# Two graph layers: weighted neighbour sums, dense updates and row normalization

A Trainium2 kernel in raw Bass, and a series of changes to it. Each change is traced through the code, then its result is given.

The kernel alternates an edge phase and a dense phase, once per layer. The edge phase walks windows of 512 edges: the Pool engine gathers rows by index, the other engines form weighted messages and sum those with equal targets, and the Pool engine scatter-adds the sums into `agg[n]`, which SP clears beforehand. The dense phase walks `NCH` chunks of 1024 rows through six slots (`S = 6`): loads, products on the Tensor engine, an L2 scaling with a residual add, and a normalization in place in `y[s]`, which `store` copies out. Each engine runs its own step list, where a step with offset `behind` handles chunk `k - behind` in turn `k`. Semaphores that count windows or chunks, or DMA completions in sixteens, order the engines.

## The inputs

The reference program's inputs, by name, type and shape:

~~~text
x: float32 [100000, 64]
src: int32 [50000]
dst: int32 [50000]
edge_weight: float32 [50000]
L0_gnn_W1: float32 [64, 64]
L0_gnn_W2: float32 [64, 64]
L0_gnn_b1: float32 [1, 64]
L0_gnn_b2: float32 [1, 64]
L1_gnn_W1p: float32 [64, 64]
L1_gnn_b1p: float32 [64]
L1_gnn_W2p: float32 [64, 64]
L1_gnn_b2p: float32 [64]
L1_gnn_W1u: float32 [128, 64]
L1_gnn_b1u: float32 [64]
L1_gnn_W2u: float32 [64, 64]
L1_gnn_b2u: float32 [64]
~~~

## The kernel

This version passes the check below. Parts that the changes do not touch are left out, as marked.

~~~python
import numpy as np
import concourse.bass as bass
from concourse import mybir
from contextlib import ExitStack
F32 = mybir.dt.float32
BF16 = mybir.dt.bfloat16
I32 = mybir.dt.int32
ALU = mybir.AluOpType
ACT = mybir.ActivationFunctionType
AX_X = mybir.AxisListType.X
P = 128
D = 64
WT = 4
WE = WT * P
G = 8
CR = P * G
FW = G * D
GH = G // 2
L2_EPS = 1e-12
LN_EPS = 1e-5
SLOPE = 0.2
AHEAD = 16
# ... lines 23 to 28 left out
    def wait(self, sem, k):
        if self.j is not None:
            self.eng.wait_ge(sem, self.count[k])
        elif k >= 0:
            self.eng.wait_ge(sem, k + 1)
    def wait_slot(self, sems, k, times, since=0):
        n = (k - since) // self.per + 1
        if self.j is not None:
            self.eng.wait_ge(sems[k % self.per], self.lap[n, times])
        elif n > 0:
            self.eng.wait_ge(sems[k % self.per], n * times)
    def at(self, k, size):
        return k * size if self.j is None else self.eng.snap(self.j * (self.per * size) + k * size)
def run_turns(eng, per, first, start, turns, last, body, counts=(), laps=()):
    for k in range(first, start):
        body(Turns(eng, per), k)
    with eng.Fori(0, turns) as j:
        t = Turns(eng, per, j, counts, laps)
        for k in range(start, start + per):
            body(t, k)
    for k in range(start + turns * per, last + 1):
        body(Turns(eng, per), k)
def gnn_kernel(nc, x, src, dst, edge_weight, w1a, w2a, b1a, b2a, w1p, b1p, w2p, b2p, w1u, b1u, w2u, b2u, out):
    N = x.shape[0]
    E = src.shape[0]
    EC = E // P
    ER = E - EC * P
    NWIN = 2 * -(-E // (2 * WE))
    TILES = NWIN * WT
    assert TILES > EC
    NCH = -(-N // CR)
    TAIL = N - (NCH - 1) * CR
    TG = next(g for g in range(G, 0, -1) if TAIL % g == 0 and TAIL // g <= P)
    TP = TAIL // TG
    TRASH = N + 1
    AROWS = P * -(-(TRASH + WE) // P)
    EXTRA = next(p for p in range(P, 0, -1) if (AROWS - N) % p == 0)
    ZC = AROWS // P * D
    ZPARTS = next(z for z in range(20, 200) if ZC % z == 0)
    x1 = nc.dram_tensor("x1", (N, D), F32, kind="Internal").ap()
    agg = [nc.dram_tensor(f"agg{n}", (AROWS, D), F32, kind="Internal").ap() for n in range(2)]
    ctx = ExitStack()
    with ctx:
        def sb(name, shape, dt=F32, c=ctx):
            return c.enter_context(nc.sbuf_tensor(name, shape, dt))
        def pb(name, c):
            return c.enter_context(nc.psum_tensor(name, [P, 512], F32))
        def sem(name, c=ctx):
            return c.enter_context(nc.semaphore(name))
# ... lines 78 to 95 left out
        NB = NB0 + NB1 + NB2
# ... lines 97 to 99 left out
        bias = sb("bias", [P, NB], BF16)
        bias0, bias1, bias2 = bias[:, 0:NB0], bias[:, NB0:NB0 + NB1], bias[:, NB0 + NB1:NB]
        zeros = sb("zeros", [P, max(ZC // ZPARTS, FW)])
        loaded = sem("loaded")
        prepared = sem("prepared")
        made = sem("made")
        weights_in = sem("weights_in")
        chain = sem("chain")
        split_done = sem("split_done")
        zeroed0 = [sem(f"zeroed0_{s}") for s in range(2)]
        zeroed1 = sem("zeroed1")
        zeros_made = sem("zeros_made")
        table_loads, weight_loads = [], []
        for t, s in ((gather_idx[0], src), (scatter_raw[0], dst), (ew, edge_weight), (gather_idx[1], dst), (scatter_raw[1], src)):
            table_loads.append((t[:, 0:EC], s[0:EC * P].rearrange("(p t) -> p t", p=P)))
            if ER:
                table_loads.append((t[0:ER, EC:EC + 1], s[EC * P:E].rearrange("(p t) -> p t", t=1)))
        for t, w in ((wp1, w1p), (wp2, w2p), (wu2, w2u)):
            weight_loads += [(t[0:D, 0:D], w), (t[D:2 * D, D:2 * D], w)]
        weight_loads += [(wz[0:D, 0:D], w1a), (wz[D:2 * D, D:2 * D], w2a),
# ... lines 120 to 128 left out
        N_TABLES, N_WEIGHTS = 16 * len(table_loads), 16 * len(weight_loads)
        with nc.Block() as block:
            @block.vector
            def _(dve):
                dve.memset(zeros[:, :], 0.0).then_inc(zeros_made, 1)
                for t, pad in ((gather_idx[0], 0), (gather_idx[1], 0), (scatter_raw[0], N), (scatter_raw[1], N)):
                    dve.memset(t[:, EC:TILES], pad)
                dve.memset(ew[:, EC:TILES], 0.0).then_inc(prepared, 1)
                dve.memset(ones3[:, :], 0.0).then_inc(prepared, 1)
                dve.wait_ge(prepared, 2)
                dve.memset(ones3[0:3, :], 1.0)
                dve.wait_ge(made, 4)
                dve.tensor_copy(trash[:, :], trash_i[:, :])
                dve.tensor_copy(earlier_b[:, :], earlier[:, :])
                dve.wait_ge(loaded, N_TABLES)
                for n in range(2):
                    dve.tensor_copy(sw[n][:, :, 0:WT], scatter_raw[n][:, :].rearrange("p (k b) -> p k b", b=WT))
                    dve.tensor_copy(sw[n][:, :, WT:2 * WT], ew[:, :].rearrange("p (k b) -> p k b", b=WT))
            @block.gpsimd
            def _(pool):
                pool.memset(ident[:, :], 0.0).then_inc(made, 1)
                pool.memset(earlier[:, :], 1.0).then_inc(made, 1)
                pool.wait_ge(made, 2)
                pool.affine_select(out=ident[:, :], in_=ident[:, :], compare_op=ALU.not_equal, fill=1.0, base=0,
                                   pattern=[[-1, P]], channel_multiplier=1)
                pool.affine_select(out=earlier[:, :], in_=earlier[:, :], compare_op=ALU.is_gt, fill=0.0, base=0,
                                   pattern=[[-1, P]], channel_multiplier=1).then_inc(made, 1)
                pool.iota(trash_i[:, :], pattern=[[P, WT]], base=TRASH, channel_multiplier=1).then_inc(made, 1)
            @block.sync
            def _(sp):
                sp.wait_ge(prepared, 1)
                for to, of in table_loads:
                    sp.dma_start(to, of).then_inc(loaded, 16)
                sp.wait_ge(loaded, N_TABLES)
        def edge_phase(n, table_in, table_out):
            c = ExitStack()
            with c:
# ... lines 166 to 168 left out
                PRE = min(AHEAD, NWIN - 4) if n == 0 else 0
# ... lines 170 to 172 left out
                START = PRE + 2 if PRE else 4
# ... lines 174 to 213 left out
                with nc.Block() as block:
                    @block.sync
                    def _(sp):
                        def body(t, k):
                            s = k % 2
                            at = t.at(k, 1)
                            if k >= PRE:
                                at4 = t.at(k, WT)
                                t.wait_slot(gathered, k - 2, 16 * WT, PRE)
                                sp.dma_start(idx[s][:, :], gather_idx[n][:, bass.ds(at4, WT)]).then_inc(idx_in[s], 16)
                            t.wait(indexed, k - 2)
                            sp.dma_start(win[s][:, :], sw[n][:, bass.ds(at, 1), :].rearrange("p o b -> p (o b)")
                                         ).then_inc(win_in[s], 16)
                        for k in range(2):
                            body(Turns(sp, 2), k)
                        if n == 0:
                            sp.wait_ge(zeros_made, 1)
                            cleared = agg[0].rearrange("(p r) f -> p (r f)", p=P)
                            for z in range(ZPARTS):
                                cut = slice(z * ZC // ZPARTS, (z + 1) * ZC // ZPARTS)
                                if z >= 2:
                                    sp.wait_ge(zeroed0[z % 2], 16 * (z // 2))
                                sp.dma_start(cleared[:, cut], zeros[:, 0:ZC // ZPARTS]).then_inc(zeroed0[z % 2], 16)
                        run_turns(sp, 2, 2, START, (NWIN - START) // 2, NWIN - 1, body, range(START - 2, START),
                                  (((START - PRE) // 2, 16 * WT),))
                        if n == 0:
                            sp.wait_ge(prepared, 3)
                            for to, of in weight_loads:
                                sp.dma_start(to, of).then_inc(weights_in, 16)
                            sp.wait_ge(split_done, 1)
                            for r in range(3):
                                sp.dma_start(bias[r:r + 1, :], bparts[0:1, r, :]).then_inc(weights_in, 16)
                            sp.wait_ge(weights_in, N_WEIGHTS + 48)
                    @block.gpsimd
                    def _(pool):
                        def body(t, k):
                            s = k % 2
                            if PRE <= k < NWIN or t.j is not None:
                                t.wait_slot(idx_in, k, 16, PRE)
                                t.wait(multiplied if n == 0 else turned, k - 2)
                                pool.sem_inc(passed, 1)
                                for b in range(WT):
                                    pool.indirect_dma_start(
                                        out=xg[s][:, b, :], out_offset=None, in_=table_in[:, :],
                                        in_offset=bass.IndirectOffsetOnAxis(ap=idx[s][:, b:b + 1], axis=0),
                                    ).then_inc(gathered[s], 16)
                            if k >= 2:
                                if k == 2 and n == 0 and t.j is None:
                                    for z in range(2):
                                        pool.wait_ge(zeroed0[z], 16 * len(range(z, ZPARTS, 2)))
                                t.wait(copied, k - 2)
                                t.wait(indexed, k - 2)
                                t.wait_slot(scattered, k - 3, 16 * WT)
                                pool.sem_inc(passed, 1)
                                for b in range(WT):
                                    pool.indirect_dma_start(
                                        out=table_out[:, :],
                                        out_offset=bass.IndirectOffsetOnAxis(ap=sidx[s][:, b:b + 1], axis=0),
                                        in_=ms[s][:, b, :], in_offset=None, compute_op=ALU.add,
                                    ).then_inc(scattered[s], 16)
                        for k in range(PRE):
                            for b in range(WT):
                                at = k * WT + b
                                pool.indirect_dma_start(
                                    out=xg_pre[:, k, b, :], out_offset=None, in_=table_in[:, :],
                                    in_offset=bass.IndirectOffsetOnAxis(ap=gather_idx[n][:, at:at + 1], axis=0),
                                ).then_inc(gathered_pre[k // 4], 16)
                        run_turns(pool, 2, 2 if PRE else 0, START, (NWIN - START) // 2, NWIN + 1, body,
                                  range(START - 2, START),
                                  (((START - PRE) // 2 + 1, 16), (START // 2 - 1, 16 * WT), (START // 2, 16 * WT)))
                        for s in range(2):
                            pool.wait_ge(scattered[s], 16 * WT * (NWIN // 2))
                    @block.tensor
                    def _(pe):
                        def spread_rows(t, k):
                            t.wait_slot(win_in, k, 16)
                            t.wait(rows_in, k - 2)
                            for b in range(WT):
                                last = pe.transpose(rowp[k % 2][:, b * P:(b + 1) * P],
                                                    win[k % 2][:, b:b + 1].to_broadcast([P, P]), ident[:, :])
                            last.then_inc(rows_up, 1)
                        def transpose_neighbours(t, k):
                            s = k % 2
                            t.wait_slot(gathered, k, 16 * WT)
                            t.wait(gelu1, k - 2)
                            for q in range(2):
                                last = pe.transpose(ffn[s][:, q * P:(q + 1) * P],
                                                    xg[s][:, 2 * q:2 * q + 2, :].rearrange("p a f -> p (a f)"), ident[:, :])
                            last.then_inc(turned, 1)
                        def first_product(t, k):
                            s = k % 2
# ... lines 305 to 307 left out
                        def second_product(t, k):
# ... lines 309 to 312 left out
                            for q in range(2):
                                last = pe.matmul(ffo[s][:, q * P:(q + 1) * P], g1[s][:, q, :], wp2[:, :],
                                                 start=False, stop=(q == 1))
                            last.then_inc(mixed2, 1)
                        def add_equal(t, k):
                            s = k % 2
# ... lines 319 to 346 left out
                    def _(act):
                        if n == 1:
                            act.activation(g1[0][:, 0, 0:1], ident[:, 0:1], ACT.Gelu).then_inc(preset, 1)
                            act.wait_ge(preset, 1)
                        def rows_to_sbuf(t, k):
                            t.wait(rows_up, k)
                            t.wait(compared, k - 2)
                            act.activation(rows[k % 2][:, :], rowp[k % 2][:, :], ACT.Copy).then_inc(rows_in, 1)
                        def neighbours_to_sbuf(t, k):
                            s = k % 2
                            t.wait(turned, k)
                            act.activation(nt_s[s][:, :, :].rearrange("p a f -> p (a f)"), ffn[s][:, 0:256],
                                           ACT.Copy).then_inc(turned_in, 1)
                        def first_gelu(t, k):
                            s = k % 2
                            t.wait(mixed, k)
                            act.activation(g1[s][:, :, :].rearrange("p a f -> p (a f)"), ffn[s][:, 256:512],
                                           ACT.Gelu, bias=bp1[:, 0:1]).then_inc(gelu1, 1)
                        def second_gelu(t, k):
                            s = k % 2
                            t.wait(mixed2, k)
                            t.wait(multiplied, k - 2)
                            act.activation(g2[s][:, :, :].rearrange("p a f -> p (a f)"), ffo[s][:, 0:WT * D],
                                           ACT.Gelu).then_inc(gelu2, 1)
                        def sums_to_sbuf(t, k):
                            t.wait(totalled, k)
                            t.wait_slot(scattered, k - 2, 16 * WT)
                            act.activation(ms[k % 2][:, :, :],
                                           sums[k % 2][:, 0:WT * (D + 1)].rearrange("p (a f) -> p a f", a=WT)[:, :, 0:D],
                                           ACT.Copy).then_inc(copied, 1)
                        def body(t, k):
                            here, last = t.j is not None or k < NWIN, t.j is not None or k > 0
                            if here and n == 1:
                                neighbours_to_sbuf(t, k)
                            if here:
                                rows_to_sbuf(t, k)
                            if here and n == 1:
                                first_gelu(t, k)
                            if last:
                                sums_to_sbuf(t, k - 1)
                            if here and n == 1:
                                second_gelu(t, k)
                        run_turns(act, 2, 0, START, (NWIN - START) // 2, NWIN, body, range(START - 3, START + 2),
                                  ((START // 2 - 1, 16 * WT), (START // 2, 16 * WT)))
                    @block.vector
                    def _(dve):
# ... lines 393 to 415 left out
                        def compare(t, k):
# ... lines 417 to 429 left out
                            lower = earlier_b[:, :].rearrange("p (o e) -> p o e", o=1).to_broadcast([P, WT, P])
                            dve.tensor_tensor(masked[:, :, :], own, lower, ALU.mult).then_inc(masked_in, 1)
                            t.wait(masked_in, k)
                            dve.tensor_reduce(before[s][:, :], masked[:, :, :], AX_X, ALU.add).then_inc(counted, 1)
                        def message(t, k):
                            s = k % 2
                            if n == 0:
                                if k < PRE:
                                    dve.wait_ge(gathered_pre[k // 4], 16 * WT * min(4, PRE - k // 4 * 4))
                                    of = xg_pre[:, k, :, :]
                                else:
                                    t.wait_slot(gathered, k, 16 * WT, PRE)
                                    of = xg[s][:, :, :]
                            else:
# ... lines 444 to 447 left out
                            wb = win[s][:, WT:2 * WT].rearrange("p (b o) -> p b o", o=1).to_broadcast([P, WT, D])
                            dve.tensor_tensor(m[:, :, :], of, wb, ALU.mult).then_inc(multiplied, 1)
                            cut = [part[s][q][:, :, 0:D] for q in range(3)]
                            t.wait(multiplied, k)
                            t.wait(summed, k - 2)
                            dve.tensor_copy(cut[0], m[:, :, :]).then_inc(part0, 1)
                            t.wait(part0, k)
                            dve.tensor_tensor(m[:, :, :], m[:, :, :], cut[0], ALU.subtract).then_inc(rest1, 1)
                            t.wait(rest1, k)
                            dve.tensor_copy(cut[1], m[:, :, :]).then_inc(part1, 1)
                            t.wait(part1, k)
                            dve.tensor_tensor(cut[2], m[:, :, :], cut[1], ALU.subtract).then_inc(messaged, 1)
                        def index(t, k):
                            s = k % 2
# ... lines 462 to 467 left out
                            dve.scalar_tensor_tensor(out=shift[s][:, :], in0=before[s][:, :], scalar=0.0, in1=shift[s][:, :],
                                                     op0=ALU.is_equal, op1=ALU.mult).then_inc(gated, 1)
                            t.wait(gated, k)
                            t.wait_slot(scattered, k - 2, 16 * WT)
# ... lines 472 to 483 left out
                                  ((START // 2 - 1, 16 * WT), (START // 2, 16 * WT), (START // 2 + 1, 16 * WT),
                                   (START // 2 + 1, 16), ((START - PRE) // 2 + 1, 16 * WT)))
                        if n == 0:
                            prepare_weights()
        def dense_phase(n):
            x_in, table_out = (x, x1) if n == 0 else (x1, out)
            c = ExitStack()
            with c:
                S = 6
                GF = 3
                GA = 4 - n
                sums_of = agg[n][0:N, :]
                pair = [sb(f"pair{n}_{s}", [P, G, 2, D], F32, c) for s in range(S)]
                xs = [sb(f"xs{n}_{s}", [P, G, D], F32, c)[:, :, :] if n == 0 else pair[s][:, :, 0, :] for s in range(S)]
                y = [sb(f"y{n}_{s}", [P, G, D], F32, c) for s in range(S)]
                small = {q: [sb(f"{q}{n}_{s}", [P, G], F32, c) for s in range(S)]
                         for q in ("ssq", "inv", "mean", "var", "rstd")}
                mhalf = sb(f"mhalf{n}", [P, G], F32, c)
                sq_a, sq_b = (sb(f"sq_{q}{n}", [P, G, D], F32, c) for q in "ab")
                turned_s = [[sb(f"turned_s{n}_{s}_{h}", [P, GH * P], F32, c) for h in range(2)] for s in range(2)]
                turned_p = [pb(f"turned_p{n}_{h}", c) for h in range(2)]
                if n == 0:
                    relu = [sb(f"relu_{h}", [P, GH, 2 * D], F32, c) for h in range(2)]
                    zp = [c.enter_context(nc.psum_tensor(f"zp{h}", [P, GH, 256], F32)) for h in range(2)]
# ... lines 508 to 510 left out
                    out_p = [pb(f"out_p{s}", c) for s in range(2)]
                loads = [sem(f"loads{n}_{s}") for s in range(S)]
                stores = [sem(f"stores{n}_{s}") for s in range(S)]
                mhalf_in = sem(f"mhalf_in{n}")
                passed = sem(f"passed_d{n}")
                two = lambda name: [sem(f"{name}{n}_{h}") for h in range(2)]
                turned = two("turned_d")
                turned_in = two("turned_in_d")
                (squared, ssq_in, ssq_ready, inv_ready, scaled, added, added_dve, mean_in, centred, squared2, var_in, var_ready,
                 rstd_ready, normed, normed_act) = (sem(f"{q}{n}") for q in (
                     "squared", "ssq_in", "ssq_ready", "inv_ready", "scaled", "added", "added_dve", "mean_in", "centred", "squared2",
                     "var_in", "var_ready", "rstd_ready", "normed", "normed_act"))
                if n == 0:
                    product = sem("product")
                    z_up, relu_in, half_added, y_half = two("z_up"), two("relu_in"), two("half_added"), two("y_half")
                    y_made = y_half[1]
                else:
                    hid_up = two("hid_up")
                    hid_in = sem("hid_in")
                    out_up = sem("out_up")
                    y_made = sem("y_made")
                START = S + 1
                TURNS = (NCH - START - 4) // S
                def run_steps(eng, steps, counts, laps):
                    def body(t, k):
                        for what, behind in steps:
                            if t.j is not None or 0 <= k - behind < NCH:
                                what(t, k - behind)
                    run_turns(eng, S, min(b for _, b in steps), START, TURNS, NCH - 1 + max(b for _, b in steps), body,
                              counts, laps)
                def wide(t, first=0):
                    return t[:, first:G].rearrange("p (g o) -> p g o", o=1).to_broadcast([P, G - first, D])
                def flat(t):
                    return t.rearrange("p g f -> p (g f)")
                with nc.Block() as block:
                    @block.sync
                    def _(sp):
                        def rows_of(table, t, k):
                            at = t.at(k, CR)
                            if t.j is None and k == NCH - 1:
                                return table[at:at + TAIL, :].rearrange("(p g) f -> p g f", g=TG), TP, TG
                            return table[bass.ds(at, CR), :].rearrange("(p g) f -> p g f", g=G), P, G
                        def load(t, k):
                            s = k % S
                            xr, p, g = rows_of(x_in, t, k)
                            ar, p, g = rows_of(sums_of, t, k)
                            t.wait(added, k - S)
                            t.wait(added_dve, k - S)
                            for h in range(2):
                                t.wait(turned[h], k - S)
                            sp.dma_start(xs[s][0:p, 0:g, :], xr).then_inc(loads[s], 16)
                            sp.dma_start(pair[s][0:p, 0:g, 1, :], ar).then_inc(loads[s], 16)
                        def store(t, k):
                            s = k % S
                            to, p, g = rows_of(table_out, t, k)
                            t.wait(normed, k)
                            t.wait(normed_act, k)
                            sp.dma_start(to, y[s][0:p, 0:g, :]).then_inc(stores[s], 16)
                        def clear(t, k):
                            to, p, g = rows_of(agg[1], t, k)
                            sp.dma_start(to, zeros[0:p, 0:g * D].rearrange("p (g f) -> p g f", g=g)).then_inc(zeroed1, 16)
                        if n == 0:
                            sp.dma_start(agg[1][N:AROWS, :].rearrange("(p r) f -> p (r f)", p=EXTRA),
                                         zeros[0:EXTRA, 0:(AROWS - N) // EXTRA * D]).then_inc(zeroed1, 16)
                        run_steps(sp, ((load, -3), (store, 5)) + (((clear, 0),) if n == 0 else ()), range(START - 5, START + S + 3 - S), ())
                        for s in range(S):
                            sp.wait_ge(stores[s], 16 * len(range(s, NCH, S)))
                        if n == 0:
                            sp.wait_ge(zeroed1, 16 * (NCH + 1))
                    @block.gpsimd
                    def _(pool):
                        pool.memset(mhalf[:, :], -0.5).then_inc(mhalf_in, 1)
                        pool.wait_ge(mhalf_in, 1)
                        def add(t, k):
                            s = k % S
                            t.wait(scaled, k)
                            pool.tensor_tensor(y[s][:, GF:G, :], y[s][:, GF:G, :], xs[s][:, GF:G, :], ALU.add).then_inc(added, 1)
                        def multiply(t, k):
                            s = k % S
                            t.wait_slot(loads, k, 32)
                            for h in range(2):
                                t.wait(turned[h], k - S)
                            pool.tensor_tensor(pair[s][:, :, 0, :], xs[s], pair[s][:, :, 1, :], ALU.mult
                                               ).then_inc(product, 1)
                        def inverse_norm(t, k):
                            t.wait(ssq_ready, k)
                            pool.tensor_tensor(small["inv"][k % S][:, :], small["ssq"][k % S][:, :], mhalf[:, :], ALU.pow
                                               ).then_inc(inv_ready, 1)
                        def inverse_deviation(t, k):
                            t.wait(var_ready, k)
                            pool.tensor_tensor(small["rstd"][k % S][:, :], small["var"][k % S][:, :], mhalf[:, :], ALU.pow
                                               ).then_inc(rstd_ready, 1)
                        if n == 0:
                            run_steps(pool, ((add, 3), (inverse_norm, 2), (multiply, -2), (inverse_deviation, 4)),
                                      range(START - 4, START + S), ((2, 32), (3, 32)))
                        else:
                            run_steps(pool, ((inverse_norm, 2), (inverse_deviation, 4), (add, 2)),
                                      range(START - 4, START + S - 2), ())
                    @block.tensor
                    def _(pe):
                        def transpose_half(h):
                            def step(t, k):
                                s = k % S
                                if n == 0:
                                    t.wait(product, k)
                                else:
                                    t.wait_slot(loads, k, 32)
                                t.wait(turned_in[h], k - 1)
                                for g in range(GH):
                                    last = pe.transpose(turned_p[h][:, g * P:(g + 1) * P], pair[s][:, h * GH + g, :, :].rearrange("p a f -> p (a f)"),
                                                        ident[:, :])
                                last.then_inc(turned[h], 1)
                            return step
                        def products_half(h):
                            def step(t, k):
                                t.wait(turned_in[h], k)
                                t.wait(half_added[h], k - 1)
                                for g in range(0, GH, 2):
                                    pe.matmul(zp[h][:, g:g + 2, 0:3 * D], ones3[:, :],
                                              bias0.rearrange("p (g f) -> p g f", g=2), start=True, stop=False)
                                    for e in range(2):
                                        last = pe.matmul(zp[h][:, g + e, 0:3 * D],
                                                         turned_s[k % 2][h][:, (g + e) * P:(g + e + 1) * P], wz[:, :],
                                                         start=False, stop=(e == 1))
                                last.then_inc(z_up[h], 1)
                            return step
                        def hidden_half(h):
                            def step(t, k):
                                t.wait(turned_in[h], k)
                                t.wait(hid_in, k - 2)
                                pe.matmul(hid_p[k % 2][h * D:(h + 1) * D, :], wu1[:, :], turned_s[k % 2][h][:, :],
                                          start=True, stop=True).then_inc(hid_up[h], 1)
                            return step
                        def outputs(t, k):
                            t.wait(hid_in, k)
                            t.wait(y_made, k - 2)
                            pe.matmul(out_p[k % 2][:, :], ones3[:, :], bias2, start=True, stop=False)
                            to = out_p[k % 2][:, :].rearrange("p (h g f) -> p h g f", h=2, g=GH)
                            for g in range(GH):
                                last = pe.matmul(to[:, :, g, :], hid_s[k % 2][:, g * P:(g + 1) * P], wu2[:, :],
                                                 start=False, stop=(g == GH - 1))
                            last.then_inc(out_up, 1)
                        if n == 0:
                            run_steps(pe, ((products_half(0), 0), (transpose_half(1), -2), (transpose_half(0), -1),
                                           (products_half(1), -1)), range(START - 1, START + S + 2), ())
                        else:
                            run_steps(pe, ((hidden_half(0), 0), (transpose_half(0), -1), (transpose_half(1), -2),
                                           (outputs, 0), (hidden_half(1), -1)),
                                      range(START - 2, START + S + 1), ((2, 32), (3, 32)))
                    @block.scalar
                    def _(act):
                        if n == 1:
                            act.activation(hid_s[0][:, 0:1], ident[:, 0:1], ACT.Gelu).then_inc(passed, 1)
                            act.wait_ge(passed, 1)
                        def turned_to_sbuf(h):
                            def step(t, k):
                                t.wait(turned[h], k)
                                t.wait(z_up[h] if n == 0 else hid_up[h], k - 2)
                                act.activation(turned_s[k % 2][h][:, :], turned_p[h][:, :], ACT.Copy).then_inc(turned_in[h], 1)
                            return step
                        def relus(h):
                            def step(t, k):
                                t.wait(z_up[h], k)
                                t.wait(y_half[h], k - 1)
                                act.activation(relu[h][:, :, :], zp[h][:, :, 0:2 * D], ACT.Relu, scale=1.0 - SLOPE
                                               ).then_inc(relu_in[h], 1)
                            return step
                        def gelu_hidden(t, k):
                            for h in range(2):
                                t.wait(hid_up[h], k)
                            t.wait(out_up, k - 2)
                            act.activation(hid_s[k % 2][:, :], hid_p[k % 2][:, :], ACT.Gelu, bias=bu1[:, 0:1]
                                           ).then_inc(hid_in, 1)
                        def gelu_out(t, k):
                            t.wait(out_up, k)
                            t.wait_slot(stores, k - S, 16)
                            act.activation(flat(y[k % S][:, :, :]), out_p[k % 2][:, :], ACT.Gelu).then_inc(y_made, 1)
                        def square(t, k):
                            if n == 0:
                                t.wait(y_half[0], k)
                            t.wait(y_made, k)
                            t.wait(ssq_in, k - 1)
                            act.activation(sq_a[:, :, :], y[k % S][:, :, :], ACT.Square).then_inc(squared, 1)
                        def square_centred(t, k):
                            t.wait(centred, k)
                            t.wait(var_in, k - 1)
                            act.activation(sq_b[:, :, :], y[k % S][:, :, :], ACT.Square, scale=D ** -0.5
                                           ).then_inc(squared2, 1)
                        def normalize_rows(t, k):
                            s = k % S
                            t.wait(rstd_ready, k)
                            t.wait(centred, k)
                            for g in range(GA):
                                last = act.activation(y[s][:, g, :], y[s][:, g, :], ACT.Copy, scale=small["rstd"][s][:, g:g + 1])
                            last.then_inc(normed_act, 1)
                        if n == 0:
                            run_steps(act, ((square, 2), (relus(1), 1), (square_centred, 4), (relus(0), 1),
                                            (turned_to_sbuf(0), 0), (turned_to_sbuf(1), -1), (normalize_rows, 5)),
                                      range(START - 5, START + S + 1), ())
                        else:
                            run_steps(act, ((gelu_hidden, 1), (turned_to_sbuf(0), 0), (square_centred, 4),
                                            (turned_to_sbuf(1), -1), (gelu_out, 1), (square, 1),
                                            (normalize_rows, 5)),
                                      range(START - 5, START + S + 1), ((1, 16),))
                    @block.vector
                    def _(dve):
                        def halves(h):
                            return slice(h * GH, (h + 1) * GH)
                        def first_add(h):
                            def step(t, k):
                                t.wait(relu_in[h], k)
                                t.wait_slot(stores, k - S, 16)
# ... lines 723 to 725 left out
                        def second_add(h):
                            def step(t, k):
                                yh = y[k % S][:, halves(h), :]
                                t.wait(half_added[h], k)
                                dve.tensor_tensor(yh, yh, relu[h][:, :, D:2 * D], ALU.add).then_inc(y_half[h], 1)
                            return step
                        def sum_squares(t, k):
                            t.wait(squared, k)
                            dve.tensor_reduce(small["ssq"][k % S][:, :], sq_a[:, :, :], AX_X, ALU.add).then_inc(ssq_in, 1)
                        def guard_squares(t, k):
                            ssq = small["ssq"][k % S]
                            t.wait(ssq_in, k)
                            dve.tensor_scalar(ssq[:, :], ssq[:, :], L2_EPS, None, ALU.max).then_inc(ssq_ready, 1)
                        def scale(t, k):
                            s = k % S
                            t.wait(inv_ready, k)
                            dve.tensor_tensor(y[s][:, GF:G, :], y[s][:, GF:G, :],
                                              wide(small["inv"][s], GF), ALU.mult).then_inc(scaled, 1)
                            for g in range(GF):
                                last = dve.scalar_tensor_tensor(out=y[s][:, g, :], in0=y[s][:, g, :], scalar=small["inv"][s][:, g:g + 1],
                                                                in1=xs[s][:, g, :], op0=ALU.mult, op1=ALU.add)
                            last.then_inc(added_dve, 1)
                        def mean(t, k):
                            s = k % S
                            t.wait(added, k)
                            t.wait(added_dve, k)
                            dve.tensor_reduce(small["mean"][s][:, :], y[s][:, :, :], AX_X, ALU.add).then_inc(mean_in, 1)
                        def centre(t, k):
                            s = k % S
                            t.wait(mean_in, k)
                            dve.scalar_tensor_tensor(out=y[s][:, :, :], in0=wide(small["mean"][s]), scalar=-1.0 / D,
                                                     in1=y[s][:, :, :], op0=ALU.mult, op1=ALU.add).then_inc(centred, 1)
                        def variance(t, k):
                            t.wait(squared2, k)
                            dve.tensor_reduce(small["var"][k % S][:, :], sq_b[:, :, :], AX_X, ALU.add).then_inc(var_in, 1)
                        def guard_variance(t, k):
                            var = small["var"][k % S]
                            t.wait(var_in, k)
                            dve.tensor_scalar(var[:, :], var[:, :], LN_EPS, None, ALU.add).then_inc(var_ready, 1)
                        def normalize(t, k):
                            s = k % S
                            t.wait(rstd_ready, k)
                            dve.tensor_tensor(y[s][:, GA:G, :], y[s][:, GA:G, :], wide(small["rstd"][s], GA), ALU.mult
                                              ).then_inc(normed, 1)
                        if n == 0:
                            run_steps(dve, ((second_add(1), 1), (scale, 2), (sum_squares, 1), (normalize, 5), (first_add(1), 0),
                                            (guard_squares, 1), (variance, 3), (mean, 2), (guard_variance, 3),
                                            (first_add(0), 0), (centre, 2), (second_add(0), 0)),
                                      range(START - 5, START + S), ((1, 16), (2, 16)))
                        else:
                            run_steps(dve, ((centre, 3), (scale, 2), (guard_squares, 1), (normalize, 5), (variance, 3),
                                            (mean, 2), (guard_variance, 3), (sum_squares, 0)),
# ... lines 778 to 782 left out
_INS = ['x', 'src', 'dst', 'edge_weight', 'L0_gnn_W1', 'L0_gnn_W2', 'L0_gnn_b1', 'L0_gnn_b2', 'L1_gnn_W1p', 'L1_gnn_b1p',
        'L1_gnn_W2p', 'L1_gnn_b2p', 'L1_gnn_W1u', 'L1_gnn_b1u', 'L1_gnn_W2u', 'L1_gnn_b2u']
def kernel(**inputs):
# ... lines 786 to 791 left out
    for name in _INS:
        a = _np.ascontiguousarray(inputs[name])
        arrays[f"in_{name}"] = a
        args.append(nc.dram_tensor(f"in_{name}", a.shape, _mybir.dt.from_np(a.dtype), kind="ExternalInput").ap())
    args.append(nc.dram_tensor("out_0", arrays["in_x"].shape, _mybir.dt.float32, kind="ExternalOutput").ap())
# ... lines 797 to 800 left out
~~~

## The check

Each version is built for the chip and then run in the instruction-level simulator with its race detector on. The run must end, and the outputs must be finite and agree with the reference within bounds. A version can fail by a data race (a PSUM bank conflict among them), a semaphore race, a deadlock, NaN or inf, wrong values, a read of memory that it has not written, or a refusal by the build. The simulator fills memory that was never written with NaN and refuses most reads of bytes that still belong to an earlier tile.

## Change 1, to the kernel above

This one passes the check and is taken as given; a later change starts from it.

~~~diff
--- before.py
+++ after.py
@@ -740,7 +740,8 @@
                             s = k % S
                             t.wait(inv_ready, k)
                             dve.tensor_tensor(y[s][:, GF:G, :], y[s][:, GF:G, :],
-                                              wide(small["inv"][s], GF), ALU.mult).then_inc(scaled, 1)
+                                              small["inv"][s][:, GF:G].rearrange("p (g o) -> p g o", o=1).to_broadcast([P, G - GF, D]),
+                                              ALU.mult).then_inc(scaled, 1)
                             for g in range(GF):
                                 last = dve.scalar_tensor_tensor(out=y[s][:, g, :], in0=y[s][:, g, :], scalar=small["inv"][s][:, g:g + 1],
                                                                 in1=xs[s][:, g, :], op0=ALU.mult, op1=ALU.add)
~~~

## Change 2, on top of change 1

~~~diff
--- before.py
+++ after.py
@@ -490,8 +490,7 @@
             c = ExitStack()
             with c:
                 S = 6
-                GF = 3
-                GA = 4 - n
+                GF = 2 + n
                 sums_of = agg[n][0:N, :]
                 pair = [sb(f"pair{n}_{s}", [P, G, 2, D], F32, c) for s in range(S)]
                 xs = [sb(f"xs{n}_{s}", [P, G, D], F32, c)[:, :, :] if n == 0 else pair[s][:, :, 0, :] for s in range(S)]
@@ -517,9 +516,9 @@
                 turned = two("turned_d")
                 turned_in = two("turned_in_d")
                 (squared, ssq_in, ssq_ready, inv_ready, scaled, added, added_dve, mean_in, centred, squared2, var_in, var_ready,
-                 rstd_ready, normed, normed_act) = (sem(f"{q}{n}") for q in (
+                 rstd_ready, normed) = (sem(f"{q}{n}") for q in (
                      "squared", "ssq_in", "ssq_ready", "inv_ready", "scaled", "added", "added_dve", "mean_in", "centred", "squared2",
-                     "var_in", "var_ready", "rstd_ready", "normed", "normed_act"))
+                     "var_in", "var_ready", "rstd_ready", "normed"))
                 if n == 0:
                     product = sem("product")
                     z_up, relu_in, half_added, y_half = two("z_up"), two("relu_in"), two("half_added"), two("y_half")
@@ -538,8 +537,8 @@
                                 what(t, k - behind)
                     run_turns(eng, S, min(b for _, b in steps), START, TURNS, NCH - 1 + max(b for _, b in steps), body,
                               counts, laps)
-                def wide(t, first=0):
-                    return t[:, first:G].rearrange("p (g o) -> p g o", o=1).to_broadcast([P, G - first, D])
+                def wide(t):
+                    return t[:, :].rearrange("p (g o) -> p g o", o=1).to_broadcast([P, G, D])
                 def flat(t):
                     return t.rearrange("p g f -> p (g f)")
                 with nc.Block() as block:
@@ -564,7 +563,6 @@
                             s = k % S
                             to, p, g = rows_of(table_out, t, k)
                             t.wait(normed, k)
-                            t.wait(normed_act, k)
                             sp.dma_start(to, y[s][0:p, 0:g, :]).then_inc(stores[s], 16)
                         def clear(t, k):
                             to, p, g = rows_of(agg[1], t, k)
@@ -696,21 +694,13 @@
                             t.wait(var_in, k - 1)
                             act.activation(sq_b[:, :, :], y[k % S][:, :, :], ACT.Square, scale=D ** -0.5
                                            ).then_inc(squared2, 1)
-                        def normalize_rows(t, k):
-                            s = k % S
-                            t.wait(rstd_ready, k)
-                            t.wait(centred, k)
-                            for g in range(GA):
-                                last = act.activation(y[s][:, g, :], y[s][:, g, :], ACT.Copy, scale=small["rstd"][s][:, g:g + 1])
-                            last.then_inc(normed_act, 1)
                         if n == 0:
                             run_steps(act, ((square, 2), (relus(1), 1), (square_centred, 4), (relus(0), 1),
-                                            (turned_to_sbuf(0), 0), (turned_to_sbuf(1), -1), (normalize_rows, 5)),
+                                            (turned_to_sbuf(0), 0), (turned_to_sbuf(1), -1)),
                                       range(START - 5, START + S + 1), ())
                         else:
                             run_steps(act, ((gelu_hidden, 1), (turned_to_sbuf(0), 0), (square_centred, 4),
-                                            (turned_to_sbuf(1), -1), (gelu_out, 1), (square, 1),
-                                            (normalize_rows, 5)),
+                                            (turned_to_sbuf(1), -1), (gelu_out, 1), (square, 1)),
                                       range(START - 5, START + S + 1), ((1, 16),))
                     @block.vector
                     def _(dve):
@@ -766,7 +756,7 @@
                         def normalize(t, k):
                             s = k % S
                             t.wait(rstd_ready, k)
-                            dve.tensor_tensor(y[s][:, GA:G, :], y[s][:, GA:G, :], wide(small["rstd"][s], GA), ALU.mult
+                            dve.tensor_tensor(y[s][:, :, :], y[s][:, :, :], wide(small["rstd"][s]), ALU.mult
                                               ).then_inc(normed, 1)
                         if n == 0:
                             run_steps(dve, ((second_add(1), 1), (scale, 2), (sum_squares, 1), (normalize, 5), (first_add(1), 0),
~~~

The change removes `normalize_rows` and `normed_act`, gives all groups of `y[s]` to the Vector engine's `normalize`, and sets `GF` to `2 + n`. Two things are to be checked: whether `normed` alone orders `store` behind every write of `y[s]`, and whether `scale`'s two parts and the Pool engine's `add` still cover each group exactly once, with `added` and `added_dve` ordering their readers, in both phases.

`normalize` is now one `tensor_tensor` over `y[s][:, :, :]`, all 8 groups, with `.then_inc(normed, 1)`. It waits for `rstd_ready`, which stands behind `var_ready`, `var_in`, `squared2` and `centred`, so `centre` has written and `square_centred` has read before it overwrites. `store` waits for `normed` of its chunk, and that one increment stands for all 512 columns. The next writers, `first_add` in phase 0 and `gelu_out` in phase 1, wait for `stores`. This place holds.

`GF` is 2 in phase 0 and 3 in phase 1. `scale` multiplies groups `GF:G`, six or five of them, and raises `scaled`; `add` takes the same `GF:G` behind it and raises `added`. Groups 0 to `GF - 1` go through `scalar_tensor_tensor`, and since the Vector queue is a strict FIFO, `added_dve` on the last one covers the loop. `mean` and `load` wait for both semaphores. Each group is scaled and added once.

The calls of `wide` in `centre` and `normalize` pass one argument, which is what its new signature takes.

Verdict: it passes the check.

Result: the version passed the check.

## Change 3, on top of change 2

~~~diff
--- before.py
+++ after.py
@@ -106,8 +106,7 @@
         weights_in = sem("weights_in")
         chain = sem("chain")
         split_done = sem("split_done")
-        zeroed0 = [sem(f"zeroed0_{s}") for s in range(2)]
-        zeroed1 = sem("zeroed1")
+        zeroed = [sem(f"zeroed{n}") for n in range(2)]
         zeros_made = sem("zeros_made")
         table_loads, weight_loads = [], []
         for t, s in ((gather_idx[0], src), (scatter_raw[0], dst), (ew, edge_weight), (gather_idx[1], dst), (scatter_raw[1], src)):
@@ -231,9 +230,7 @@
                             cleared = agg[0].rearrange("(p r) f -> p (r f)", p=P)
                             for z in range(ZPARTS):
                                 cut = slice(z * ZC // ZPARTS, (z + 1) * ZC // ZPARTS)
-                                if z >= 2:
-                                    sp.wait_ge(zeroed0[z % 2], 16 * (z // 2))
-                                sp.dma_start(cleared[:, cut], zeros[:, 0:ZC // ZPARTS]).then_inc(zeroed0[z % 2], 16)
+                                sp.dma_start(cleared[:, cut], zeros[:, 0:ZC // ZPARTS]).then_inc(zeroed[0], 16)
                         run_turns(sp, 2, 2, START, (NWIN - START) // 2, NWIN - 1, body, range(START - 2, START),
                                   (((START - PRE) // 2, 16 * WT),))
                         if n == 0:
@@ -259,8 +256,7 @@
                                     ).then_inc(gathered[s], 16)
                             if k >= 2:
                                 if k == 2 and n == 0 and t.j is None:
-                                    for z in range(2):
-                                        pool.wait_ge(zeroed0[z], 16 * len(range(z, ZPARTS, 2)))
+                                    pool.wait_ge(zeroed[0], 16 * ZPARTS)
                                 t.wait(copied, k - 2)
                                 t.wait(indexed, k - 2)
                                 t.wait_slot(scattered, k - 3, 16 * WT)
@@ -566,15 +562,15 @@
                             sp.dma_start(to, y[s][0:p, 0:g, :]).then_inc(stores[s], 16)
                         def clear(t, k):
                             to, p, g = rows_of(agg[1], t, k)
-                            sp.dma_start(to, zeros[0:p, 0:g * D].rearrange("p (g f) -> p g f", g=g)).then_inc(zeroed1, 16)
+                            sp.dma_start(to, zeros[0:p, 0:g * D].rearrange("p (g f) -> p g f", g=g)).then_inc(zeroed[1], 16)
                         if n == 0:
                             sp.dma_start(agg[1][N:AROWS, :].rearrange("(p r) f -> p (r f)", p=EXTRA),
-                                         zeros[0:EXTRA, 0:(AROWS - N) // EXTRA * D]).then_inc(zeroed1, 16)
+                                         zeros[0:EXTRA, 0:(AROWS - N) // EXTRA * D]).then_inc(zeroed[1], 16)
                         run_steps(sp, ((load, -3), (store, 5)) + (((clear, 0),) if n == 0 else ()), range(START - 5, START + S + 3 - S), ())
                         for s in range(S):
                             sp.wait_ge(stores[s], 16 * len(range(s, NCH, S)))
                         if n == 0:
-                            sp.wait_ge(zeroed1, 16 * (NCH + 1))
+                            sp.wait_ge(zeroed[1], 16 * (NCH + 1))
                     @block.gpsimd
                     def _(pool):
                         pool.memset(mhalf[:, :], -0.5).then_inc(mhalf_in, 1)
~~~

The change replaces `zeroed0` and `zeroed1` by a two-entry list `zeroed`, counts all clears of `agg[0]` on `zeroed[0]`, and drops the wait between them. Two things are to be checked: whether the Pool engine's wait for `16 * ZPARTS` passes only after every clear of `agg[0]` has landed, and whether the `ZPARTS` clears may all be in flight together on one semaphore without an order among them.

SP issues `ZPARTS` clears, each with `.then_inc(zeroed[0], 16)`. The Pool engine executes `pool.wait_ge(zeroed[0], 16 * ZPARTS)` ahead of its first scatter, at `k == 2`, which is below `START`. The clears add `16 * ZPARTS` in all, so one missing increment leaves the sum at `16 * ZPARTS - 1` or less. The Trainium skill, "DMA: Bandwidth & Descriptors", states that each engine's increment lands only after that engine's data. The wait therefore passes only when every clear has landed.

Each clear writes its own `cut`, columns `z * ZC // ZPARTS` to `(z + 1) * ZC // ZPARTS`, and `ZC % ZPARTS == 0` makes the slices equal and disjoint. All read `zeros`, which SP takes after `sp.wait_ge(zeros_made, 1)`. Disjoint writes from one finished source need no order among them, and the Pool's wait for the whole sum can be met in one way only.

`zeroed[1]` receives 16 for the extra rows and 16 for each of `NCH` chunks. SP waits for `16 * (NCH + 1)`, again the whole sum.

Verdict: it passes the check.

Result: the version passed the check.

## Change 4, to the kernel above

~~~diff
--- before.py
+++ after.py
@@ -564,7 +564,6 @@
                             s = k % S
                             to, p, g = rows_of(table_out, t, k)
                             t.wait(normed, k)
-                            t.wait(normed_act, k)
                             sp.dma_start(to, y[s][0:p, 0:g, :]).then_inc(stores[s], 16)
                         def clear(t, k):
                             to, p, g = rows_of(agg[1], t, k)
~~~

The change removes the wait for `normed_act` from `store`, which now waits for `normed` alone before its DMA out of `y[s]`. Two things are to be checked: whether `store` is still ordered behind the writes of `normalize_rows` to groups `0:GA` of `y[s]`, and whether the next writer of `y[s]`, which waits for `stores[s]`, is still ordered behind `normalize_rows`.

`normalize_rows` writes groups 0 to `GA - 1` on the Scalar engine and raises `normed_act`; `normalize` writes `GA:G` on the Vector engine and raises `normed`. In phase 0, turn `k`, the Vector engine runs `sum_squares` for chunk `k - 1` before `normalize` for `k - 5`. It waits for a `square` that the Scalar engine's strict FIFO holds in turn `k + 1`, behind `normalize_rows` for `k - 5`. That orders the earlier chunks.

`run_steps` drops `sum_squares` once `k - 1` reaches `NCH`. In turn `NCH + 1`, `normalize` handles chunk `NCH - 4`. The last Scalar step waited for is `square_centred` of chunk `NCH - 3`, by `variance` one turn earlier, and it stands just ahead of `normalize_rows` for `NCH - 4`.

The next writer in phase 0, `first_add` of chunk `k + S`, also waits for `relu_in`, raised two Scalar turns behind `normalize_rows` of chunk `k`; that place holds. At chunk `NCH - 4`, however, `normed` lets the DMA of `store` read `y[s]` unordered with the Scalar engine's writes: a data race.

Verdict: it fails with a data race.

Result: the version failed with a data race.

~~~text
RaceCondition: Single-core race (core 0)
READ(y0_4) without proper synchronization with prior op WRITE(y0_4) which is Activation instruction #1159, but this READ is only synchronized with Activation instructions through #1158. The current op is SDMA packets on HWDGE queue of SP (qSPDynamicHW) engines 0,1,2,3,4,5,6,7,8,9,10,11,12,13,14,15 (#637 on engine 0).
Prior Instruction I-4565 : ACT Activation wait:S[centred0]>=95 out=[dt.float32@y0_4_set:[[512, 128], [1, 64]]] in=[dt.float32@y0_4_set:[[512, 128], [1, 64]], 0, dt.float32@rstd0_4_set:[[8, 128], [1, 1]], 0] func=ActivationFunctionType.Copy 
[cut]
~~~
